# A change to a kernel

A Trainium2 kernel in raw Bass. Each change is traced through the code before it is run; then its result is given, and at the end why.

## The kernel

This version passes the check below. Parts that the changes do not touch are left out, as marked.

~~~python
from contextlib import ExitStack
import numpy as np
import concourse.bass as bass
from concourse import mybir
F32 = mybir.dt.float32
I32 = mybir.dt.int32
BF16 = mybir.dt.bfloat16
FP16 = mybir.dt.float16
U16 = mybir.dt.uint16
ALU = mybir.AluOpType
ACT = mybir.ActivationFunctionType
AX = mybir.AxisListType
P = 128
N = 3125
D = 256
# ... lines 16 to 25 left out
RING = 5
NB = -(-(E // PAIR + NT) // (TWO * RING)) * RING
# ... lines 28 to 36 left out
SPAN = 512
# ... lines 38 to 44 left out
def at(tensor, t, width):
    if isinstance(t, int):
        return tensor[:, t * width:(t + 1) * width]
    return tensor[:, bass.ds(t * width, width)]
# ... lines 49 to 64 left out
    def __init__(self, eng, sem, base=0):
        self.eng, self.sem, self.base, self.n = eng, sem, base, 0
# ... lines 67 to 82 left out
    def ps(self, name, shape, dtype=F32):
        return self.ctx.enter_context(self.nc.psum_tensor(f"{self.name}_{name}", shape, dtype))
    def sem(self, name):
        self.sems.append(self.nc.alloc_semaphore(f"{self.name}_{name}"))
        return self.sems[-1]
# ... lines 88 to 94 left out
        self.before = s.sb("before", [P, P])
# ... lines 96 to 142 left out
        self.ps = s.ps("turn", [P, 2, 512])
# ... lines 144 to 204 left out
def setup(net):
    nc = net.nc
    with ExitStack() as ctx:
# ... lines 208 to 216 left out
        def _(sp):
# ... lines 218 to 223 left out
            sp.dma_start(tokens.rearrange("p (n c) -> p n c", c=512),
                         net.zeros[:, :].unsqueeze(1).to_broadcast([P, tokens.shape[1] // 512, 512])).then_inc(net.tokens_cleared, 16)
# ... lines 226 to 266 left out
        t["ps"] = s.ps("ps_sums", [P, 2, 512])
# ... lines 268 to 345 left out
class CellNumbering:
# ... lines 347 to 349 left out
    ROWS = EC // PARTS
# ... lines 351 to 361 left out
        self.before = s.sb("cell_before", [P, P], BF16)
# ... lines 363 to 366 left out
        self.hot = [s.sb(f"cell_hot{b}", [P, self.COLUMNS * KEYS], BF16) for b in range(2)]
# ... lines 368 to 387 left out
        self.ps = s.ps("cell_ps", [P, 2, 512])
# ... lines 389 to 403 left out
        bank = self.ps if c < 4 else self.t["ps"]
# ... lines 405 to 448 left out
        link(dve.tensor_copy(self.count[:, :], t["ps"][:, 1, 0:CELLS]))
# ... lines 450 to 518 left out
    def tensor(self, pe, net):
# ... lines 520 to 550 left out
        for j in range(EC):
# ... lines 552 to 556 left out
            own = self.ident[0:self.ROWS, row:row + 1].to_broadcast([self.ROWS, P])
# ... lines 558 to 560 left out
            pe.matmul(out, own, at(self.upto_low, i, CELLS), start=False, stop=True).then_inc(self.run_ready, 1)
# ... lines 562 to 642 left out
def l0_gnn_nodes(net):
# ... lines 644 to 649 left out
    with ExitStack() as ctx:
# ... lines 651 to 662 left out
        ps = s.ps("ps", [P, 2, 512])
# ... lines 664 to 672 left out
        def _(sp):
# ... lines 674 to 679 left out
            for to in (net.by_src, net.by_dst):
                sp.dma_start(to.records.rearrange("(p n t) r -> p n (t r)", p=P, t=BLANKS),
                             blank[to.key][:, :].unsqueeze(1).to_broadcast([P, ST // BLANKS, BLANKS * to.width])).then_inc(to.blanked, 16)
# ... lines 683 to 756 left out
class Gather:
    def __init__(self, s, net, placed, table, width, lo):
# ... lines 759 to 769 left out
        self.pool_tick = s.sem("pool_tick")
# ... lines 771 to 781 left out
    def gather_batch(self, pool, q, b):
        pool.wait_ge(self.hot_ready, q + 1)
        pool.wait_ge(self.rows_free, q + 1)
        pool.sem_inc(self.pool_tick, 1)
        for k in range(BATCH):
            pool.indirect_dma_start(at(self.rows[b], k, self.width), None, self.table,
                                    bass.IndirectOffsetOnAxis(self.idx[b][:, k:k + 1], 0)).then_inc(self.rows_loaded[b], 16)
# ... lines 789 to 800 left out
    def hot(self, eng, q, i, b, tick=None):
        eng.wait_ge(self.rec_loaded[b], i * 16 + 16)
        eng.wait_ge(self.hot_free, q + 1)
        if tick is not None:
            eng.sem_inc(tick, 1)
            eng.tensor_copy(self.idx[b][:, :], self.column(b, self.placed.far))
            for k in range(BATCH):
                ins = eng.tensor_scalar(at(self.onehot[b], k, P), self.net.columns[:, :], self.column(b, self.placed.near, k),
                                        None, ALU.is_equal)
            ins.then_inc(self.hot_ready, 1)
            return
        eng.tensor_copy(self.idx[b][:, :], self.column(b, self.placed.far))
        mark_nodes(eng, self.net, self.onehot[b], self.column(b, self.placed.near)).then_inc(self.hot_ready, 1)
    def wait_rows(self, eng, i, b):
        eng.wait_ge(self.rows_loaded[b], i * 16 * BATCH + 16 * BATCH)
def skewed(eng, *stages, ring=RING, total=NB):
    deepest = max(lag for lag, _ in stages)
    assert deepest <= ring and total % ring == 0
    def alone(t):
        for lag, step in stages:
            q = t - lag
            if 0 <= q < total:
                step(q, q // ring, q % ring)
    for t in range(ring):
        alone(t)
    with eng.Fori(0, total // ring - 1) as j:
        for u in range(ring):
            for lag, step in stages:
                b = (u - lag) % ring
                i = j + 1 if u >= lag else j
                step(i * ring + b, i, b)
    for t in range(total, total + deepest):
        alone(t)
# ... lines 834 to 839 left out
        ins = pe.matmul(ps[:, lo:lo + n], net.zeros[:, 0:P], net.zeros[:, 0:n], start=opens, stop=not opens)
    return ins
BESIDE = EC // NB * NB
def l0_gnn_edges(net):
# ... lines 844 to 846 left out
    with ExitStack() as ctx:
# ... lines 848 to 861 left out
        total = [s.sb(f"total{k}", [P, D]) for k in range(TWO)]
# ... lines 863 to 865 left out
        ps_s = s.ps("ps_s", [P, TWO, 512])
# ... lines 867 to 879 left out
        total_ready = s.sem("total_ready")
# ... lines 881 to 905 left out
        def _(dve):
# ... lines 907 to 916 left out
            dve.sem_inc(total_ready, TWO)
# ... lines 918 to 928 left out
            def message(q, i, b):
                g.wait_rows(dve, i, b)
                for k in range(TWO):
# ... lines 932 to 934 left out
                    dve.tensor_tensor(tiled(at(shifted, k, 2 * D), D), tiled(ps_w[:, k, 0:2 * D], D),
                                      bf2[:, :].unsqueeze(1).to_broadcast([P, 2, D]), ALU.add).then_inc(shifted_ready, 1)
# ... lines 937 to 944 left out
            def add(q, i, b):
                for k in range(TWO):
                    n = q * TWO + k
                    dve.wait_ge(summed, n + 1)
                    dve.wait_ge(total_ready, n + TWO)
                    dve.wait_ge(flushed, n + 1)
                    dve.scalar_tensor_tensor(total[k][:, :], total[1 - k][:, :], g.placed.keep[:, bass.ds(n, 1)],
                                             ps_s[:, k, 0:D], ALU.mult, ALU.add).then_inc(total_ready, 1)
            skewed(dve, (1, clamp), (0, lambda q, i, b: g.hot(dve, q, i, b)), (2, message), (1, hide), (3, add))
        @block.tensor
        def _(pe):
# ... lines 956 to 981 left out
            def add(q, i, b):
                for k in range(TWO):
                    n = q * TWO + k
                    pe.wait_ge(msg_ready, n + TWO + 1)
                    pe.wait_ge(total_ready, n + 1)
                    for m in range(2):
                        ins = pe.matmul(ps_s[:, k, 0:D], at(g.onehot[b], 2 * k + m, P), at(msg[b], 2 * k + m, D),
                                        start=m == 0, stop=m == 1)
                    ins.then_inc(summed, 1)
                pe.wait_ge(summed, q * TWO + TWO)
                pe.sem_inc(g.hot_free, 1)
            skewed(pe, (1, hide), (2, filter), (0, turn), (3, add))
        @block.scalar
        def _(act):
# ... lines 996 to 1008 left out
            def flush(q, i, b):
                for k in range(TWO):
                    n = q * TWO + k
                    blk = block_of(act, g.placed, n)
                    act.wait_ge(total_ready, n + TWO + 1)
# ... lines 1014 to 1088 left out
            def add(t, i, b):
                dve.wait_ge(updates, UN + t + 1)
                dve.wait_ge(biased, t + 1)
                dve.tensor_tensor(at(net.x, t, D), at(net.x, t, D), ps_m[:, THIRD[b], 0:D], ALU.add).then_inc(added, 1)
# ... lines 1093 to 1146 left out
def moe_front(net, name, logits, router, keeps_tokens=False, xT=None, xn=None):
    nc, a = net.nc, net.a
    by_expert = router.shape[0] == EXPERTS
    with ExitStack() as ctx:
# ... lines 1151 to 1154 left out
        ps = s.ps("ps", [P, 3, 512])
# ... lines 1156 to 1161 left out
        pool_tick = s.sem("pool_tick")
# ... lines 1163 to 1172 left out
        def _(pool):
            pool.sem_inc(copied, UN)
            with pool.Fori(0, NI) as i:
                for k in range(UN):
                    t = i * UN + k
                    if xn is not None:
                        pool.wait_ge(f.normed, t + 1)
                        pool.sem_inc(pool_tick, 1)
# ... lines 1181 to 1183 left out
                    pool.sem_inc(pool_tick, 1)
# ... lines 1185 to 1188 left out
        def _(dve):
# ... lines 1190 to 1213 left out
            skewed(dve, (0, normalize), (1, keep), (3, logit), ring=UN, total=NT)
        @block.tensor
        def _(pe):
# ... lines 1217 to 1227 left out
            skewed(pe, (0, lambda t, i, k: f.turn(pe, net, t, k)), (1, project), ring=UN, total=NT)
# ... lines 1229 to 1240 left out
def over_experts(t):
    return t[:, :].unsqueeze(2).to_broadcast([P, NT, EXPERTS])
# ... lines 1243 to 1255 left out
def choose(kind):
    def stage(net, name, logits, bias, mix):
        nc = net.nc
        with ExitStack() as ctx:
# ... lines 1260 to 1270 left out
            total = s.sb("total", [P, NT])
            top = s.sb("top", [P, NT])
            ps = s.ps("ps", [P, 2, 512])
# ... lines 1274 to 1280 left out
            if to:
# ... lines 1282 to 1286 left out
                slot = s.sb("slot", [P, NT])
# ... lines 1288 to 1314 left out
            def _(dve):
# ... lines 1316 to 1321 left out
                else:
                    dve.wait_ge(loaded, 16)
                    link(dve.tensor_tensor(by_expert(lg), by_expert(logits),
                                           bias_row[:, :].unsqueeze(1).to_broadcast([P, NT, EXPERTS]), ALU.add))
# ... lines 1326 to 1344 left out
                def place(onehot, places, into):
                    link(dve.tensor_tensor(score[:, :], onehot[:, :], places[:, :], ALU.mult))
                    link(dve.tensor_reduce(slot[:, :], by_expert(score), AX.X, ALU.add))
                    link(dve.tensor_copy(into, slot[:, :]))
# ... lines 1349 to 1381 left out
                if to:
# ... lines 1383 to 1403 left out
                    link(dve.tensor_tensor(by_expert(rest), by_expert(ahead),
                                           start[:, :].unsqueeze(1).to_broadcast([P, NT, EXPERTS]), ALU.add))
# ... lines 1406 to 1412 left out
def moe_bias(net, name, mix, bias, acc):
    nc = net.nc
    with ExitStack() as ctx:
        s = net.scope(name + "b", ctx)
        rows = s.sb("rows", [EXPERTS, D])
        own = [s.sb(f"own{b}", [P, EXPERTS]) for b in range(UN)]
        ownT = [s.sb(f"ownT{b}", [EXPERTS, P]) for b in range(UN)]
        ps_t = s.ps("ps_t", [EXPERTS, 3, 512])
        ps = s.ps("ps", [P, 3, 512])
# ... lines 1422 to 1434 left out
        def _(dve):
            dve.sem_inc(added, UN)
            def take(t, i, b):
                dve.wait_ge(turned, t + 1)
                dve.sem_inc(dve_tick, 1)
                dve.tensor_copy(own[b][:, :], at(mix, t, EXPERTS)).then_inc(taken, 1)
            def add(t, i, b):
                dve.wait_ge(biases, UN + t + 1)
                dve.tensor_tensor(at(acc, t, D), at(acc, t, D), ps[:, THIRD[b], 0:D], ALU.add).then_inc(added, 1)
            skewed(dve, (0, take), (3, add), ring=UN, total=NT)
        @block.tensor
        def _(pe):
# ... lines 1447 to 1449 left out
            def turn(t, i, b):
# ... lines 1451 to 1453 left out
                pe.transpose(ps_t[:, THIRD[b], 0:P], own[b][:, :], net.ident[:, :]).then_inc(turned, 1)
# ... lines 1455 to 1458 left out
            skewed(pe, (0, turn), (1, weigh), ring=UN, total=NT)
        @block.scalar
        def _(act):
# ... lines 1462 to 1466 left out
            skewed(act, (0, keep), ring=UN, total=NT)
def moe_experts(net, name, xT, mix, acc, layers, last):
# ... lines 1469 to 1472 left out
    H = starts[-1]
    assert all(n % 4 == 0 for n in halves)
    with ExitStack() as ctx:
# ... lines 1476 to 1483 left out
        own = [[s.sb(f"own{l}_{v}", [P, widths[l + 1]]) for v in range(min(2, len(vs)))]
               for l, (_, vs, _) in enumerate(layers)]
        ps_h = s.ps("ps_h", [P, 4, 512])
        ps_y = s.ps("ps_y", [P, 4, 512])
# ... lines 1488 to 1523 left out
        def _(pe):
# ... lines 1525 to 1530 left out
            def expert(i, e, b):
                pe.wait_ge(w_loaded[b], i * WL + WL)
                pe.sem_inc(pe_tick, 1)
                with pe.Fori(0, NI) as g:
# ... lines 1535 to 1549 left out
                    for j in range(UN):
# ... lines 1551 to 1556 left out
                        for k in range(widths[-1]):
                            ins = pe.matmul(ps_y[:, j % 4, 0:D], hT[-1][:, k * GROUP + j * P:k * GROUP + (j + 1) * P],
# ... lines 1559 to 1564 left out
        def _(act):
# ... lines 1566 to 1571 left out
            with act.Fori(0, EXPERTS // 2) as i:
                for b in range(2):
# ... lines 1574 to 1576 left out
                    copies = [act.activation(own[l][v][:, :], at(vec[l][v], e, widths[l + 1]), ACT.Copy)
                              for l in range(len(layers)) for v in range(len(own[l]))]
# ... lines 1579 to 1581 left out
                    with act.Fori(0, NI) as g:
                        q = e * NI + g
                        for l, (_, vs, func) in enumerate(layers):
# ... lines 1585 to 1587 left out
                            for c in range(halves[l]):
                                half, m = divmod(c, widths[l + 1])
                                act.wait_ge(products, q * H + starts[l] + c + 1)
                                act.activation(hT[l][:, m * GROUP + half * PART:m * GROUP + (half + 1) * PART],
                                               ps_h[:, c % 4, 0:PART], func,
                                               bias=own[l][0][:, m:m + 1],
                                               scale=own[l][1][:, m:m + 1] if len(vs) > 1 else 1.0)\
                                    .then_inc(active, 1)
        @block.vector
        def _(dve):
# ... lines 1598 to 1617 left out
            with dve.Fori(0, EXPERTS) as e:
                with dve.Fori(0, NI) as g:
                    for j in range(UN):
# ... lines 1621 to 1624 left out
                        dve.scalar_tensor_tensor(at(acc, t, D), ps_y[:, j % 4, 0:D], at(mix, t * EXPERTS + e, 1),
                                                 at(acc, t, D), ALU.mult, ALU.add).then_inc(mixed, 1)
SLICE = 2 * P
class Counting:
    EACH = 12
    HOTS = 3
    HALF = PAIRS // 2
    def __init__(self, s, net, groups):
# ... lines 1633 to 1649 left out
        self.row_i = s.sb("row_i", [P, SPAN], I32)
        self.row_far = s.sb("row_far", [P, SPAN], FP16)
        self.row_near = s.sb("row_near", [P, P], BF16)
        self.hot_near = [s.sb(f"hot_near{b}", [P, 2 * P], BF16) for b in range(self.HOTS)]
        self.hot_far = [s.sb(f"hot_far{b}", [P, 2 * SPAN], BF16) for b in range(self.HOTS)]
        self.total = [s.sb(f"total{b}", [P, SPAN], U16) for b in range(2 * self.EACH)]
        self.near_now = [s.sb(f"near_now{b}", [P, 2 * self.EACH]) for b in range(2)]
        self.far_now = [s.sb(f"far_now{b}", [P, 2 * self.EACH]) for b in range(2)]
        self.keep_now = [s.sb(f"keep_now{b}", [P, self.EACH]) for b in range(2)]
# ... lines 1659 to 1670 left out
        self.total_ready = s.sem("total_ready")
# ... lines 1672 to 1678 left out
    def prepare_pool(self, pool):
        pool.iota(self.item_i[:, :], pattern=[[1, self.run]], base=0, channel_multiplier=0).then_inc(self.iotas, 1)
        pool.iota(self.pair_i[:, :], pattern=[[self.HALF, 2]], base=0, channel_multiplier=1).then_inc(self.iotas, 1)
        pool.iota(self.row_i[:, :], pattern=[[1, SPAN]], base=0, channel_multiplier=0).then_inc(self.iotas, 1)
# ... lines 1683 to 1699 left out
    def prepare_vector(self, dve, ps):
# ... lines 1701 to 1725 left out
        dve.wait_ge(self.spread_out, 1)
        for m in range(2):
            link(dve.scalar_tensor_tensor(tiled(self.far[:, :], 2)[:, :, m], self.span[:, :], float(-SPAN), ps[:, 1 + 2 * m, 0:run],
                                          ALU.mult, ALU.add))
            link(dve.tensor_copy(tiled(self.near[:, :], 2)[:, :, m], ps[:, 2 + 2 * m, 0:run]))
    def start_tensor(self, pe):
        pe.sem_inc(self.item_summed, self.HOTS)
    def start_vector(self, dve):
        dve.sem_inc(self.total_ready, 1)
    def start_scalar(self, act):
        for n in range(2):
            act.sem_inc(self.total_stored[n], 16 * self.EACH)
    def take_scalars(self, dve, g, b):
        dve.tensor_copy(self.far_now[b][:, :], at(self.far, g, 2 * self.EACH)).then_inc(self.scalars_taken, 1)
        dve.tensor_copy(self.near_now[b][:, :], at(self.near, g, 2 * self.EACH)).then_inc(self.scalars_taken, 1)
        dve.tensor_copy(self.keep_now[b][:, :], at(self.keep, g, self.EACH)).then_inc(self.scalars_taken, 1)
        dve.wait_ge(self.scalars_taken, 3 * g + 3)
    def mark(self, dve, g, b, u):
        dve.wait_ge(self.item_summed, g * self.EACH + u + 1)
        for m in range(2):
            dve.tensor_scalar(at(self.hot_near[u % self.HOTS], m, P), self.row_near[:, :], at(self.near_now[b], u * 2 + m, 1),
                              None, ALU.is_equal)
            ins = dve.tensor_scalar(at(self.hot_far[u % self.HOTS], m, SPAN), self.row_far[:, :], at(self.far_now[b], u * 2 + m, 1),
                                    None, ALU.is_equal)
        ins.then_inc(self.marked, 1)
    def count(self, pe, ps, g, b, u):
        n = g * self.EACH + u
        pe.wait_ge(self.marked, n + 1)
        pe.wait_ge(self.total_ready, n + 1)
        for m in range(2):
            ins = pe.matmul(ps, at(self.hot_near[u % self.HOTS], m, P), at(self.hot_far[u % self.HOTS], m, SPAN), start=m == 0, stop=m == 1)
        ins.then_inc(self.item_summed, 1)
    def add(self, dve, ps, g, i, b, u):
        n = g * self.EACH + u
        slot = b * self.EACH + u
        dve.wait_ge(self.item_summed, n + self.HOTS + 1)
        dve.wait_ge(self.total_ready, n + 1)
        dve.wait_ge(self.total_stored[b], 16 * self.EACH * (i + 1))
        dve.scalar_tensor_tensor(self.total[slot][:, :], self.total[slot - 1][:, :], self.keep_now[b][:, u:u + 1], ps, ALU.mult, ALU.add)\
            .then_inc(self.total_ready, 1)
    def store(self, act, g, b, u):
        n = g * self.EACH + u
        act.wait_ge(self.total_ready, n + 2)
        act.dma_start(self.net.counts[bass.ds(n * P, P), :], self.total[b * self.EACH + u][:, :]).then_inc(self.total_stored[b], 16)
    def end_scalar(self, act):
        for n in range(2):
            act.wait_ge(self.total_stored[n], 16 * self.EACH * (self.groups // 2 + 1))
class Dispatch:
    def __init__(self, net, s, choices, groups, capacity):
        self.choices, self.groups, self.capacity = choices, groups, capacity
        self.slot_in = [s.sb(f"slot_in{c}", [P, NT], I32) for c in range(choices)]
# ... lines 1777 to 1799 left out
            ps = s.ps("ps", [P, 7, 512])
# ... lines 1801 to 1824 left out
def moe_groups(net, name, to, w1, b1, func, w2, b2, counting):
# ... lines 1826 to 1829 left out
    TILES = SLICE // P
    with ExitStack() as ctx:
# ... lines 1832 to 1834 left out
        rows = [s.sb(f"rows{b}", [P, TILES * D]) for b in range(2)]
        xT = [s.sb(f"xT{b}", [P, DC * SLICE]) for b in range(2)]
        hT = [s.sb(f"hT{b}", [P, FC * SLICE]) for b in range(2)]
        y = [s.sb(f"y{b}", [P, TILES * D]) for b in range(2)]
        b1_rows = s.sb("b1_rows", [EXPERTS * FC, P])
        b1_cols = s.sb("b1_cols", [P, EXPERTS * FC])
        b2_all = s.sb("b2_all", [P, EXPERTS * D])
        ps_t = s.ps("ps_t", [P, DC * SLICE])
        ps_h = s.ps("ps_h", [P, BANKS, 512])
        ps_y = s.ps("ps_y", [P, TILES, 512])
        if counting:
            ps_n = s.ps("ps_n", [P, 512])[:, :]
        loaded = s.sem("loaded")
        b1_turned = s.sem("b1_turned")
        b1_ready = s.sem("b1_ready")
        rows_loaded = [s.sem(f"rows_loaded{b}") for b in range(2)]
        w_in_loaded = [s.sem(f"w_in_loaded{b}") for b in range(2)]
        w_out_loaded = [s.sem(f"w_out_loaded{b}") for b in range(2)]
        turned = s.sem("turned")
        xT_ready = s.sem("xT_ready")
# ... lines 1855 to 1863 left out
        pool_tick = s.sem("pool_tick")
# ... lines 1865 to 1871 left out
        def _(sp):
# ... lines 1873 to 1881 left out
            def load_out(g, i, b):
                e = expert_of(sp, g)
                sp.wait_ge(outs, (g + 1) * TILES)
                sp.dma_start(w_out[b][:, :].rearrange("p (c n) -> p c n", c=FC), of_expert(w2, e)).then_inc(w_out_loaded[b], 16)
            skewed(sp, (0, load_in), (1, load_out), **run)
        @block.tensor
        def _(pe):
            pe.sem_inc(turned, 2)
            pe.sem_inc(hidden, 2 * BANKS)
            pe.sem_inc(outs, 2 * TILES)
# ... lines 1892 to 1894 left out
            turn_rows(pe, net, ps_y[:, 0, 0:EXPERTS * FC], b1_rows[:, :]).then_inc(b1_turned, 1)
            pe.wait_ge(b1_ready, 1)
            def turn(g, i, b):
# ... lines 1898 to 1900 left out
                for c in range(DC):
                    for t in range(TILES):
# ... lines 1903 to 1905 left out
            def hide(g, i, b):
                pe.wait_ge(w_in_loaded[b], i * 16 + 16)
                pe.wait_ge(xT_ready, g + 2)
                for n in range(BANKS):
                    pe.wait_ge(active, g * BANKS + n + 1)
                    for m in (2 * n, 2 * n + 1):
# ... lines 1912 to 1917 left out
                        if counting:
                            counting.count(pe, ps_n, g, b, m)
            def put_out(g, i, b, also):
                pe.wait_ge(w_out_loaded[b], i * 16 + 16)
                pe.wait_ge(active, (g + 2) * BANKS)
                for t in range(TILES):
                    pe.wait_ge(y_ready, g * TILES + t + 1)
                    for c in range(FC):
                        ins = pe.matmul(ps_y[:, t, 0:D], hT[b][:, c * SLICE + t * P:c * SLICE + (t + 1) * P], at(w_out[b], c, D),
# ... lines 1927 to 1931 left out
            def finish(g, i, b):
                def also(n):
                    if counting:
                        counting.count(pe, ps_n, g, b, FC + n)
# ... lines 1936 to 1943 left out
            skewed(pe, (1, hide), (0, turn), (1, finish), (2, last), **run)
        @block.scalar
        def _(act):
# ... lines 1947 to 1951 left out
            def activate(g, i, b):
                e = expert_of(act, g)
                act.wait_ge(outs, (g + 1) * TILES)
# ... lines 1955 to 1965 left out
            skewed(act, (0, activate), (1, store), **run)
# ... lines 1967 to 1969 left out
        def _(dve):
            dve.sem_inc(xT_ready, 1)
            dve.sem_inc(y_ready, TILES)
            dve.wait_ge(b1_turned, 1)
            dve.tensor_copy(b1_cols[:, :], ps_y[:, 0, 0:EXPERTS * FC]).then_inc(b1_ready, 1)
# ... lines 1975 to 1979 left out
            def put_out(g, i, b, also):
# ... lines 1981 to 1983 left out
                for t in range(TILES):
                    also(t)
                    dve.wait_ge(outs, (g + 2) * TILES + t + 1)
                    dve.tensor_tensor(at(y[b], t, D), ps_y[:, t, 0:D], at(b2_all, e, D), ALU.add).then_inc(y_ready, 1)
            def count(g, i, b, first, end):
                for u in range(first, end):
                    if u + 2 < counting.EACH:
                        counting.mark(dve, g, b, u + 2)
                    counting.add(dve, ps_n, g, i, b, u)
# ... lines 1993 to 1998 left out
            def finish(g, i, b):
# ... lines 2000 to 2002 left out
                if isinstance(g, int) and g == 0:
                    for t in range(TILES):
# ... lines 2005 to 2012 left out
            skewed(dve, (1, count_first), (0, keep), (1, finish), (2, last), **run)
        @block.gpsimd
        def _(pool):
            def store(g, i, b):
                pool.wait_ge(y_ready, (g + 2) * TILES)
                pool.sem_inc(pool_tick, 1)
# ... lines 2019 to 2023 left out
            skewed(pool, (0, store), **run)
def moe_combine(net, name, to):
    nc = net.nc
    LARGEST = float(np.finfo(np.float32).max)
    with ExitStack() as ctx:
# ... lines 2029 to 2042 left out
        def _(dve):
# ... lines 2044 to 2059 left out
            for i in range(NI):
                y, x = at(rows[0], i, UN * D), at(net.x, i, UN * D)
                dve.wait_ge(gathered[i], 16 * UN)
                link(dve.tensor_tensor(tiled(y, D), tiled(y, D), at(to.weight[0], i, UN).unsqueeze(2).to_broadcast([P, UN, D]), ALU.mult))
                for n, test in enumerate((lambda: dve.tensor_scalar(flag[:, :], y, LARGEST, None, ALU.is_gt),
# ... lines 2065 to 2067 left out
                    link(dve.copy_predicated(y, flag[:, :], fixed[:, n:n + 1].to_broadcast([P, UN * D])))
# ... lines 2069 to 2088 left out
def edge_means(net):
# ... lines 2090 to 2092 left out
    W = 17
    firsts = [sum(1 for a, _ in ATTR_PRODUCTS if a < n) for n in range(4)]
    with ExitStack() as ctx:
# ... lines 2096 to 2105 left out
        ps = s.ps("ps", [P, NT * W])
# ... lines 2107 to 2126 left out
        def repeated(ap, part):
            count = firsts[part + 1] - firsts[part]
            return ap.unsqueeze(2).to_broadcast([P, BATCH, count, 16])
        @block.sync
        def _(sp):
# ... lines 2132 to 2138 left out
            skewed(sp, (0, load), (4, keep))
# ... lines 2140 to 2142 left out
        def _(pe):
# ... lines 2144 to 2146 left out
            def add(q, i, b):
                blocks = [block_of(pe, placed, q * TWO + k) for k in range(TWO)]
                pe.wait_ge(onehot_ready, q + 1)
                for k in range(BATCH):
                    ins = pe.matmul(at(ps, blocks[k // 2], W), at(onehot[b], k, P), rec[b][:, k * n:k * n + W],
                                    start=False, stop=False)
                pe.wait_ge(third_ready, q + 1)
                pe.wait_ge(kept, q + 1)
                pe.sem_inc(pe_tick, 1)
                for k in range(BATCH):
                    ins = pe.transpose(at(ps_t[:, b, :], k, P), at(parts[b], k, P), ident[:, :])
                ins.then_inc(turned, 1)
            skewed(pe, (2, add))
            open_sums(net, pe, ps, False).then_inc(closed, 1)
        @block.scalar
        def _(act):
# ... lines 2163 to 2176 left out
            skewed(act, (0, first), (1, second), (3, keep))
# ... lines 2178 to 2180 left out
        def _(dve):
            link = Chain(dve, chain)
            dve.tensor_copy(ident[:, :], net.ident[:, :]).then_inc(ident_ready, 1)
            def hot(q, i, b):
                dve.wait_ge(loaded[b], i * 16 + 16)
                dve.wait_ge(turned, q + 1)
                mark_nodes(dve, net, onehot[b], tiled(rec[b][:, :], n)[:, :, placed.near - lo]).then_inc(onehot_ready, 1)
# ... lines 2188 to 2195 left out
            skewed(dve, (2, last), (1, take), (0, hot))
            dve.wait_ge(closed, 1)
            sums = tiled(ps[:, :], W)
            link(dve.tensor_scalar(found[:, :], sums[:, :, 16], 1.0, None, ALU.max))
            link(dve.reciprocal(found[:, :], found[:, :]))
            link(dve.tensor_tensor(tiled(net.mean16[:, :], 16), sums[:, :, 0:16],
                                   found[:, :].unsqueeze(2).to_broadcast([P, NT, 16]), ALU.mult))
# ... lines 2203 to 2206 left out
def gat_edges(net, name, heads, each, table, lo, logits_of, tops=None):
    nc = net.nc
    KH = BATCH * heads
    W = heads * (each + 1)
    UNITS = -(-heads // 2)
    FLUSH = 1 if tops is None else 2
    placed = net.by_dst
    with ExitStack() as ctx:
# ... lines 2215 to 2222 left out
        tile_top = s.sb("tile_top", [P, TWO * heads])
        top = s.sb("top", [P, RING * TWO * heads])
        shrink = [s.sb(f"shrink{b}", [P, TWO * heads]) for b in range(RING)]
        power = [s.sb(f"power{b}", [P, KH]) for b in range(RING)]
        weighted = s.sb("weighted", [P, BATCH * W])
        total = [s.sb(f"total{k}", [P, W]) for k in range(TWO)]
# ... lines 2229 to 2231 left out
        ps_s = s.ps("ps_s", [P, TWO, 512])
# ... lines 2233 to 2240 left out
        shrink_ready = s.sem("shrink_ready")
        spread_top = s.sem("spread_top")
        power_step = s.sem("power_step")
        shrunk = s.sem("shrunk")
        powered = s.sem("powered")
        weighted_ready = s.sem("weighted_ready")
        summed = s.sem("summed")
        total_ready = s.sem("total_ready")
        flushed = s.sem("flushed")
        act_tick = s.sem("act_tick")
        dve_tick = s.sem("dve_tick")
        logits = logits_of(s, g, ps_x, nodehot, logit, logit_ready, nodehot_ready)
        block = ctx.enter_context(nc.Block())
        by_head = lambda ap, n: ap.rearrange("p (h c) -> p h c", c=n)
        def top_at(b, k):
            return at(top, b * TWO + k, heads)
# ... lines 2257 to 2264 left out
        def _(dve):
            dve.memset(net.work[:, 0:NT * W], 0.0).then_inc(cleared, 1)
# ... lines 2267 to 2272 left out
            dve.sem_inc(total_ready, TWO)
# ... lines 2274 to 2277 left out
            def tops_of(k, h0):
                def step(q, i, b):
                    n = (q * TWO + k) * UNITS + h0 // 2
                    side = (k * UNITS + h0 // 2) % 2
# ... lines 2282 to 2284 left out
                    for h in range(h0, min(h0 + 2, heads)):
                        c = k * heads + h
# ... lines 2287 to 2291 left out
            def raise_first(q, i, b):
                n = q * TWO
                dve.wait_ge(topped, (n + 1) * UNITS + 2)
                dve.wait_ge(top_step, n + 1)
                dve.scalar_tensor_tensor(top_at(b, 0), top_at((b - 1) % RING, TWO - 1), fresh[:, bass.ds(n, 1)],
                                         at(tile_top, 0, heads), ALU.add, ALU.max).then_inc(top_step, 1)
            def raise_second(q, i, b):
                n = q * TWO
                dve.wait_ge(topped, (n + TWO) * UNITS + 2)
                dve.wait_ge(top_step, n + 2)
                dve.scalar_tensor_tensor(top_at(b, 1), top_at(b, 0), fresh[:, bass.ds(n + 1, 1)], at(tile_top, 1, heads),
                                         ALU.add, ALU.max).then_inc(top_step, 1)
                dve.scalar_tensor_tensor(at(shrink[b], 0, heads), top_at((b - 1) % RING, TWO - 1), fresh[:, bass.ds(n, 1)],
                                         top_at(b, 0), ALU.add, ALU.subtract).then_inc(shrink_ready, 1)
                dve.wait_ge(top_step, n + 3)
                dve.scalar_tensor_tensor(at(shrink[b], 1, heads), top_at(b, 0), fresh[:, bass.ds(n + 1, 1)], top_at(b, 1),
                                         ALU.add, ALU.subtract).then_inc(shrink_ready, 1)
            def fall(q, i, b):
# ... lines 2310 to 2312 left out
                dve.tensor_scalar(power[b][:, :], power[b][:, :], 0.0, None, ALU.min).then_inc(power_step, 1)
            def add(k):
                def step(q, i, b):
                    n = q * TWO + k
                    if k == 0:
                        dve.wait_ge(shrunk, q + 1)
                    dve.wait_ge(summed, n + TWO + 1)
                    dve.wait_ge(flushed, (n + 1) * FLUSH)
                    dve.wait_ge(total_ready, n + TWO)
                    for h in range(heads):
                        own = slice(h * (each + 1), (h + 1) * (each + 1))
                        ins = dve.scalar_tensor_tensor(total[k][:, own], total[1 - k][:, own], shrink[b][:, k * heads + h:k * heads + h + 1],
                                                       ps_s[:, k, own], ALU.mult, ALU.add)
                    ins.then_inc(total_ready, 1)
                return 4, step
            units = [tops_of(k, h0) for k in range(TWO) for h0 in range(0, heads, 2)]
            early, middle, late, hot = ((2, lambda q, i, b, part=part: part(dve, q, i, b)) for part in logits.vector_steps())
            ends = ((3, fall), add(0), late, add(1)) if UNITS > 1 else (late, (0, hot[1]), (3, fall), add(0), add(1))
            skewed(dve, *units[:UNITS + 1], (3, raise_first), *units[UNITS + 1:], early, (3, raise_second), middle, *ends)
        @block.tensor
        def _(pe):
            pe.sem_inc(g.hot_free, RING)
            pe.sem_inc(summed, TWO)
            logits.start_tensor(pe)
            def turn(q, i, b):
                pe.wait_ge(g.hot_ready, q + 1)
# ... lines 2339 to 2342 left out
            def turn_logits(k):
                def step(q, i, b):
                    pe.wait_ge(logit_ready, q + 1)
                    for h0 in range(0, heads, 2):
                        n = (q * TWO + k) * UNITS + h0 // 2
                        side = (k * UNITS + h0 // 2) % 2
                        pe.wait_ge(topped, n + 1)
                        for h in range(h0, min(h0 + 2, heads)):
                            for m in range(2):
                                c = (2 * k + m) * heads + h
                                lo = (h - h0) * PAIR + m * P
                                ins = pe.transpose(ps_row[:, side, lo:lo + P], logit[b][:, c:c + 1].to_broadcast([P, P]),
# ... lines 2355 to 2357 left out
            def add(q, i, b):
                for k in range(TWO):
                    n = q * TWO + k
                    pe.wait_ge(weighted_ready, n + 1)
                    pe.wait_ge(total_ready, n + 1)
                    for m in (2 * k, 2 * k + 1):
                        ins = pe.matmul(ps_s[:, k, 0:W], at(g.onehot[b], m, P), at(weighted, m, W), start=m == 2 * k, stop=m > 2 * k)
                    ins.then_inc(summed, 1)
            def spread(q, i, b):
                pe.wait_ge(shrink_ready, q * TWO + TWO)
                for m in range(BATCH):
                    ins = pe.matmul(at(ps_top, m, heads), at(nodehot[b], m, P), top_at(b, m // 2), start=True, stop=True)
# ... lines 2370 to 2372 left out
            skewed(pe, *([(3, turn_logits(1))] if UNITS > 1 else []), (4, add), (1, lambda q, i, b: logits.blocks(pe, q)), (3, spread),
                   (1, lambda q, i, b: logits.tensor(pe, q, i, b)), (2, turn_logits(0)),
                   *([(2, turn_logits(1))] if UNITS == 1 else []), (0, turn))
        @block.scalar
        def _(act):
# ... lines 2378 to 2387 left out
            def shrinks(q, i, b):
                act.wait_ge(shrink_ready, q * TWO + TWO)
                act.activation(shrink[b][:, :], shrink[b][:, :], ACT.Exp).then_inc(shrunk, 1)
            def weigh(q, i, b):
# ... lines 2392 to 2395 left out
                for k in range(TWO):
                    act.wait_ge(summed, q * TWO + k + 1)
                    for m in (2 * k, 2 * k + 1):
                        out = by_head(at(weighted, m, W), each + 1)
                        for h in range(heads):
                            lo = m * g.width + h * each
                            act.activation(out[:, h, 0:each], g.rows[b][:, lo:lo + each], ACT.Copy,
                                           scale=power[b][:, m * heads + h:m * heads + h + 1])
                        ins = act.activation(out[:, :, each], at(power[b], m, heads), ACT.Copy)
# ... lines 2405 to 2407 left out
            def flush(q, i, b):
                for k in range(TWO):
                    n = q * TWO + k
                    blk = block_of(act, placed, n)
                    act.wait_ge(total_ready, n + TWO + 1)
                    act.wait_ge(flushed, (n + TWO) * FLUSH)
                    act.sem_inc(act_tick, 1)
                    if tops is not None:
                        act.activation(at(tops, blk, heads), top_at(b, k), ACT.Copy).then_inc(flushed, 1)
                    act.activation(at(net.work, blk, W), total[k][:, :], ACT.Copy).then_inc(flushed, 1)
            skewed(act, (3, shrinks), (3, weigh), (0, turn), (4, flush))
class L1Logits:
    SLOPE = 0.2
    def __init__(self, net, xr, att, s, g, ps_x, nodehot, logit, logit_ready, nodehot_ready):
# ... lines 2422 to 2437 left out
        self.pool_tick = s.sem("e_pool_tick")
    def load(self, sp):
        sp.dma_start(self.we[:, :], self.net.a["L1_gnn_W_e"]).then_inc(self.loaded, 16)
        sp.wait_ge(self.split_step, 5)
        for n, (_, part) in enumerate(ATTR_PRODUCTS):
            sp.dma_start(self.we_parts[n * 16:(n + 1) * 16, :], self.we_part[part][:, :]).then_inc(self.parts_laid, 16)
    def load_batch(self, sp, q, b):
        sp.dma_start(self.attrT[b][:, :], self.net.attr_parts[bass.ds(q * P, P), :]).then_inc(self.attr_loaded[b], 16)
    def gather(self, pool):
        skewed(pool, (0, lambda q, i, b: self.g.hot(pool, q, i, b, self.pool_tick)), (0, lambda q, i, b: self.g.gather_batch(pool, q, b)),
               (2, lambda q, i, b: self.multiply(pool, q)))
    def hot(self, dve, q, i, b):
        pass
    def start_vector(self, dve):
        dve.sem_inc(self.x_read, TWO)
        dve.sem_inc(self.g.rec_free, RING)
        dve.wait_ge(self.loaded, 16)
        for n in range(3):
            dve.tensor_copy(self.we_part[n][:, :], self.we[:, :]).then_inc(self.split_step, 1)
            dve.wait_ge(self.split_step, 2 * n + 1)
            if n < 2:
# ... lines 2459 to 2462 left out
    def start_scalar(self, act):
        pass
# ... lines 2465 to 2478 left out
    def vector_steps(self):
        return self.vector_early, self.vector_middle, self.vector_late, self.hot
# ... lines 2481 to 2495 left out
    def multiply(self, pool, q):
        for k in range(TWO):
            e = tiled(self.e[k][:, :], D)
            pool.wait_ge(self.bent, q * TWO + k + 1)
            pool.sem_inc(self.pool_tick, 1)
            pool.tensor_tensor(e, e, self.att[:, :].unsqueeze(1).to_broadcast([P, 2, D]), ALU.mult).then_inc(self.times_att, 1)
# ... lines 2502 to 2506 left out
def l1_gnn(net):
    H, C = 4, 64
# ... lines 2509 to 2521 left out
def l1_nodes(net, xr, res, att, own_logit):
    nc, a = net.nc, net.a
    H, C = 4, 64
    W = H * (C + 1)
    table = net.table(D)
    with ExitStack() as ctx:
# ... lines 2528 to 2536 left out
        ps = s.ps("ps", [P, 3, 2 * 512])
# ... lines 2538 to 2559 left out
        def _(dve):
# ... lines 2561 to 2589 left out
            skewed(dve, (0, normalize), (3, join_right), (2, left), (3, bend), (2, right), (3, attend), (2, residual),
                   (3, reduce), (2, join_left), ring=UN, total=NT)
        @block.tensor
        def _(pe):
# ... lines 2594 to 2607 left out
            skewed(pe, (0, turn), (1, project), ring=UN, total=NT)
        @block.scalar
        def _(act):
# ... lines 2611 to 2617 left out
            skewed(act, (0, keep), ring=UN, total=NT)
def l1_finish(net, res, own_logit, top):
    nc = net.nc
    H, C = 4, 64
    W = H * (C + 1)
    with ExitStack() as ctx:
# ... lines 2624 to 2626 left out
        total = s.sb("total", [P, NT * H])
# ... lines 2628 to 2636 left out
        acc = net.work[:, 0:NT * W].rearrange("p (n c) -> p n c", c=C + 1)
        def every(t):
            return t[:, :].unsqueeze(2).to_broadcast([P, NT * H, C])
# ... lines 2640 to 2650 left out
        def _(dve):
# ... lines 2652 to 2662 left out
            heads = low[:, :].rearrange("p (n c) -> p n c", c=C)
            link(dve.tensor_tensor(heads, acc[:, :, 0:C], every(top), ALU.mult))
            link(dve.tensor_tensor(v, v, low[:, :], ALU.add))
            dve.wait_ge(xl_loaded, 16)
            link(dve.tensor_tensor(heads, xl[:, :].rearrange("p (n c) -> p n c", c=C), every(own_logit), ALU.mult))
# ... lines 2668 to 2675 left out
def gcn_dense(net, hs):
# ... lines 2677 to 2680 left out
    with ExitStack() as ctx:
        s = net.scope("l2d", ctx)
        counts = [s.sb(f"counts{b}", [P, SPAN], U16) for b in range(SLOTS_IN)]
        wide = [s.sb(f"wide{b}", [P, SPAN]) for b in range(WIDE)]
        diag = [s.sb(f"diag{b}", [P, P]) for b in range(2)]
        dinv_row = s.sb("dinv_row", [P, SPANS * SPAN])
        scaled = [s.sb(f"scaled{b}", [P, SPAN]) for b in range(2)]
        hT = [s.sb(f"hT{b}", [P, SPAN]) for b in range(2)]
# ... lines 2689 to 2691 left out
        ps = s.ps("ps", [P, 2, 512])
# ... lines 2693 to 2743 left out
        def _(pe):
# ... lines 2745 to 2767 left out
            def multiply(c, g, t, n, k):
                k_in = CONVS[c][0]
                lhsT = at(hs[c % 2], t, k_in)
                if t == 0 and n >= 2:
                    pe.wait_ge(span_scaled, n - 1)
                if g == 0 and c and t % 4 == 0:
                    pe.wait_ge(taken, (c - 1) * SPANS + t // 4 + 1)
                wait_cast(pe, k)
                pe.matmul(ps[0:k_in, n % 2, 0:width(g)], lhsT, wide[k % WIDE][:, 0:width(g)], start=t == 0, stop=False)\
                    .then_inc(multiplied, 1)
                if t == PROJECT and n:
                    project(n - 1)
                if t == NT - 1:
                    for j, own in enumerate(tiles(g)):
                        ins = pe.matmul(ps[0:k_in, n % 2, j * P:(j + 1) * P], at(hs[c % 2], own, k_in), net.ident[:, :],
                                        start=False, stop=own == tiles(g)[-1])
                    ins.then_inc(span_summed, 1)
            spans_of(multiply, lambda: project(len(CONVS) * SPANS - 1))
        @block.vector
        def _(dve):
# ... lines 2788 to 2792 left out
            def scale(n):
# ... lines 2794 to 2799 left out
                dve.tensor_tensor(scaled[n % 2][0:k_in, 0:width(g)], ps[0:k_in, n % 2, 0:width(g)],
                                  dinv_row[0:k_in, g * SPAN:g * SPAN + width(g)], ALU.mult).then_inc(span_scaled, 1)
# ... lines 2802 to 2824 left out
        def _(pool):
            for c in range(len(CONVS)):
                if c == 1:
                    pool.wait_ge(loaded, 112)
                    pool.tensor_tensor(tiled(net.x[:, :], D), tiled(net.x[:, :], D),
                                       last_bias[:, :].unsqueeze(1).to_broadcast([P, NT, D]), ALU.add).then_inc(biased, 1)
# ... lines 2831 to 2834 left out
        def _(act):
            for g in range(SPANS):
                act.wait_ge(diag_used, tiles(g)[-1] + 1)
                act.activation(dinv_row[:, g * SPAN:g * SPAN + width(g)], ps_p[:, g % 4 // 2, g % 2 * 512:g % 2 * 512 + width(g)], ACT.Copy)\
# ... lines 2839 to 2871 left out
def gcn_nodes(net, name, out, weights):
    nc, a = net.nc, net.a
    n = a[weights].shape[1]
    with ExitStack() as ctx:
# ... lines 2876 to 2878 left out
        ps = s.ps("ps", [P, 3, 512])
# ... lines 2880 to 2887 left out
        def _(dve):
# ... lines 2889 to 2895 left out
            skewed(dve, (0, start), (3, take_out), ring=UN, total=NT)
        @block.tensor
        def _(pe):
# ... lines 2899 to 2907 left out
            skewed(pe, (0, lambda t, i, k: f.turn(pe, net, t, k, D, pe_tick)), (1, project), ring=UN, total=NT)
# ... lines 2909 to 2919 left out
class L3Logits:
# ... lines 2921 to 2927 left out
    def load(self, sp):
        pass
    def load_batch(self, sp, q, b):
        pass
    def gather(self, pool):
        self.g.gather(pool)
    def hot(self, dve, q, i, b):
        self.g.hot(dve, q, i, b)
    def start_vector(self, dve):
        dve.sem_inc(self.g.rec_free, RING)
    def start_tensor(self, pe):
        pass
    def start_scalar(self, act):
        pass
    def blocks(self, pe, q):
        pass
    def tensor(self, pe, q, i, b):
        pass
    def vector_steps(self):
        return self.vector_early, self.vector_middle, self.vector_late, self.hot
# ... lines 2948 to 2972 left out
def l3_nodes(net, wide):
    nc, a = net.nc, net.a
    W = D + 1
    table = net.table(W)
    with ExitStack() as ctx:
# ... lines 2978 to 2988 left out
        h = s.sb("h", [P, NT * W])
# ... lines 2990 to 2993 left out
        ps = s.ps("ps", [P, 3, 512])
# ... lines 2995 to 3007 left out
        def _(sp):
# ... lines 3009 to 3015 left out
            for i in range(NI):
                sp.wait_ge(h_ready, (2 + i) * UN)
                sp.dma_start(node_rows(table, i * UN, UN), tiled(at(h, i, UN * W), W)).then_inc(stored, 16)
            sp.wait_ge(stored, NI * 16)
        @block.vector
        def _(dve):
# ... lines 3022 to 3039 left out
            def attend(t, i, k):
                dve.wait_ge(biased, UN + t + 1)
                dve.sem_inc(dve_tick, 1)
                dve.tensor_copy(h[:, bass.ds(t * W, D)], at(held, k, D))
                dve.tensor_tensor_reduce(at(prod, k, D), at(held, k, D), attn[:, :], 1.0, 0.0,
                                         ALU.mult, ALU.add, dot[:, k:k + 1]).then_inc(dotted, 1)
            def finish(t, i, k):
                dve.wait_ge(dotted, t + 1)
                dve.tensor_scalar(h[:, bass.ds(t * W + D, 1)], dot[:, k:k + 1], const[:, :], None, ALU.add).then_inc(h_ready, 1)
# ... lines 3049 to 3076 left out
def l3_finish(net):
    nc = net.nc
    W = D + 1
# ... lines 3080 to 3126 left out
~~~

## The check

Each version is built for the chip and then run in the instruction-level simulator with its race detector on. The run must end, and the outputs must be finite and agree with the reference within bounds. A version can fail by a data race, a semaphore race, a deadlock, NaN or inf, wrong values, a read of memory that it has not written, or a refusal by the build. The simulator fills memory that was never written with NaN and refuses most reads of bytes that still belong to an earlier tile. The race detector takes semaphore waits and drains, with what follows from them, as order. Queue order serves between TensorE's matmuls and transposes, except in the row-tile case below; on another engine it does not order a compute instruction's write after an earlier compute instruction's read, whatever the distance. It also counts as data races, when nothing orders them, two engines on one PSUM bank and 32-partition quadrant, reads included; two matmuls from different row tiles of one tiling mode into one bank and quadrant; and two Pool instructions in which different Q7 cores both read or both write the same 16 partitions, the cores being counted from each operand's start partition. A wait on an engine's compute instruction covers its earlier compute instructions. Most reads of SBUF or PSUM bytes last written under another tensor's name are refused, padding included.

## Change 1, to the kernel above

~~~diff
--- before.py
+++ after.py
@@ -1731,7 +1731,7 @@
     def start_tensor(self, pe):
         pe.sem_inc(self.item_summed, self.HOTS)
     def start_vector(self, dve):
-        dve.sem_inc(self.total_ready, 1)
+        dve.sem_inc(self.total_ready, 2)
     def start_scalar(self, act):
         for n in range(2):
             act.sem_inc(self.total_stored[n], 16 * self.EACH)
@@ -1753,19 +1753,19 @@
         pe.wait_ge(self.marked, n + 1)
         pe.wait_ge(self.total_ready, n + 1)
         for m in range(2):
-            ins = pe.matmul(ps, at(self.hot_near[u % self.HOTS], m, P), at(self.hot_far[u % self.HOTS], m, SPAN), start=m == 0, stop=m == 1)
+            ins = pe.matmul(ps[:, u % 2, :], at(self.hot_near[u % self.HOTS], m, P), at(self.hot_far[u % self.HOTS], m, SPAN), start=m == 0, stop=m == 1)
         ins.then_inc(self.item_summed, 1)
     def add(self, dve, ps, g, i, b, u):
         n = g * self.EACH + u
         slot = b * self.EACH + u
         dve.wait_ge(self.item_summed, n + self.HOTS + 1)
-        dve.wait_ge(self.total_ready, n + 1)
+        dve.wait_ge(self.total_ready, n + 2)
         dve.wait_ge(self.total_stored[b], 16 * self.EACH * (i + 1))
-        dve.scalar_tensor_tensor(self.total[slot][:, :], self.total[slot - 1][:, :], self.keep_now[b][:, u:u + 1], ps, ALU.mult, ALU.add)\
+        dve.scalar_tensor_tensor(self.total[slot][:, :], self.total[slot - 1][:, :], self.keep_now[b][:, u:u + 1], ps[:, u % 2, :], ALU.mult, ALU.add)\
             .then_inc(self.total_ready, 1)
     def store(self, act, g, b, u):
         n = g * self.EACH + u
-        act.wait_ge(self.total_ready, n + 2)
+        act.wait_ge(self.total_ready, n + 3)
         act.dma_start(self.net.counts[bass.ds(n * P, P), :], self.total[b * self.EACH + u][:, :]).then_inc(self.total_stored[b], 16)
     def end_scalar(self, act):
         for n in range(2):
@@ -1841,9 +1841,12 @@
         b2_all = s.sb("b2_all", [P, EXPERTS * D])
         ps_t = s.ps("ps_t", [P, DC * SLICE])
         ps_h = s.ps("ps_h", [P, BANKS, 512])
-        ps_y = s.ps("ps_y", [P, TILES, 512])
         if counting:
-            ps_n = s.ps("ps_n", [P, 512])[:, :]
+            ps_y = s.ps("ps_y", [P, TILES * D])[:, :].rearrange("p (t d) -> p t d", t=TILES)
+            ps_n = s.ps("ps_n", [P, 2, 512])
+        else:
+            ps_y = s.ps("ps_y", [P, TILES, 512])
+            ps_n = None
         loaded = s.sem("loaded")
         b1_turned = s.sem("b1_turned")
         b1_ready = s.sem("b1_ready")
~~~

### Trace

1. The diff, hunk by hunk.
 - `start_vector`: the preset of `total_ready` goes from 1 to 2.
 - `count`: the matmul pair writes `ps[:, u % 2, :]` in place of `ps`.
 - `add`: waits for `total_ready` at n + 2 and reads `ps[:, u % 2, :]`.
 - `store`: waits for `total_ready` at n + 3.
 - `moe_groups` with counting: `ps_y` becomes a `[P, TILES * D]` PSUM tensor viewed as (t d), and `ps_n` becomes `[P, 2, 512]`. Without counting `ps_y` keeps its shape and `ps_n` is None.

2. `total_ready` arithmetic. The preset is 2 and each `add` gives 1.
 - `add` for n waits for n + 2, so adds 0 to n-1 are done. For n = 0 the preset alone meets it; for n = 1 the wait is 3, which needs add 0. The read of `self.total[slot - 1]` is therefore still after its write.
 - `store` for n waits for n + 3, which needs adds 0 to n. For n = 0 that is 3, reached by add 0.
 - `count` for n waits for n + 1: n = 0 and n = 1 pass on the preset, and n = 2 needs 3, so add 0. In general add n-2 is done.
 All of these increments beyond the preset come from the vector queue, so no second producer can satisfy a wait early.

3. Is the slot rule right for the two `ps_n` banks? `EACH` is 12, which is even, so u % 2 equals n % 2 across groups: n = 11 uses bank 1, and n = 12 (u = 0) uses bank 0. Count n writes the bank last read by add n-2, and its wait covers that add. Count n+1 can run while add n reads, but in the other 2 KiB bank, since 512 fp32 fill one bank. The two banks are disjoint and the rotation holds.

4. Do the `hot_near` and `hot_far` rings survive the looser count? `mark` waits for `item_summed` at n + 1 with a preset of 3 (`HOTS`), so for n = 3 it needs count 0 finished, which frees slot 0. `count` waits for `marked` at n + 1. Neither wait depends on the preset that moved. `add` waits for `item_summed` at n + 4, so count n is done. This closes.

5. Does a cycle appear? `count` waits for less than before relative to the adds, and `add` and `store` wait for the same events as before. No deadlock follows.

6. Operands. `ps[:, u % 2, :]` is a `[P, 512]` fp32 output and the moving operand is `SPAN` = 512 columns, one bank. The vector add has one PSUM tensor input, which the Trainium skill's PSUM page allows. `ps_y[:, 0, 0:EXPERTS * FC]` must fit the 256 columns of t = 0 to stay within that tile; the values of `EXPERTS` and `FC` are not printed, but the whole view is a legal 512 columns in any case if the count is at most 256.

7. PSUM space. `ps_y` falls from TILES = 256 / 128 = 2 banks to 2 * 256 * 4 = 2048 bytes, one bank. `ps_n` rises from one to two. The sum is unchanged.

8. So both tiles of `ps_y` now lie in one bank: t = 0 in columns 0 to 255, t = 1 in columns 256 to 511, on all 128 partitions. Which engines touch that bank, and are they ordered? PE writes with
 `pe.wait_ge(y_ready, g * TILES + t + 1)` and then matmuls into `ps_y[:, t, 0:D]`. DVE reads after `dve.wait_ge(outs, (g + 2) * TILES + t + 1)` and increments `y_ready`.
 Group 0 by hand: the `outs` preset is 2 * TILES = 4 and the `y_ready` preset is 2.
 - PE t = 0: needs `y_ready` 1, passes. It writes columns 0 to 255, and `outs` becomes 5.
 - DVE t = 0: needs 0 + 4 + 1 = 5, passes, and reads `ps_y[:, 0, 0:D]`.
 - PE t = 1: needs `y_ready` 2, met by the preset. It writes `ps_y[:, 1, 0:D]` in the same bank.
 Nothing in these waits holds PE t = 1 until DVE t = 0 has read.
 Group 1: PE t = 1 needs `y_ready` 4, met by both adds of group 0; DVE t = 0 of group 1 would bring 5. The same pair is open on every trip.

9. Could counting order the pair indirectly? The `also` calls on PE are partly unseen (lines 1927 to 1931), but a count waits only for `marked` at n + 1 and `total_ready` at n + 1. On DVE, `also(t)` stands before the wait on `outs`, so the work of `also(0)` precedes the read of t = 0; only work of `also(1)` or later follows that read. PE would have to wait, before its first t = 1 matmul, for a mark or an add from `also(1)`. The change loosens counting to add n-2, and marks run two ahead, so such an edge is less likely than before. The lines that would settle exactly which counts fall at t = 0 are left out; no printed line supplies the edge.

10. The other direction: PE t = 0 of group g + 1 needs `y_ready` (g + 1) * 2 + 1, which with preset 2 covers only DVE t = 0 of group g. DVE t = 1 of group g could still read the bank. Until the last group, `hide` for g + 2 comes first in `skewed` and issues counts whose later `total_ready` waits need adds of group g + 2, which follow DVE's `put_out` of g. That direction is probably closed.

11. Accumulation bits. A `start` matmul at t = 1 clears bits over the bank, including t = 0. The t = 0 group has issued all its c matmuls by then, and only bits are cleared, not data, so the values of t = 0 remain. No wrong sum follows from this alone.

12. Weighing. The `ps_n` rotation, the presets and the hot rings hold. The fault is the packed `ps_y`: a TensorE write to t = 1 and a VectorE read of t = 0 share one bank and all four quadrants with no wait between them. The Trainium skill's PSUM page says disjoint columns of one bank still collide, and the check counts it as a race. It is met in the first counting group. The forecast is a data race on the `ps_y` bank, with the unseen `also` placement as the only doubt.

Verdict before the run: it fails with a data race (chance of passing: 7 in 100).

### Result

The version failed with a data race.

~~~text
PsumBankConflict: PSUM bank conflict (core 0): DVE READ(l1fg_ps_y) and the earlier PE WRITE(l1fg_ps_y) both use PSUM bank 5, partitions 0-31, and nothing orders them: the earlier instruction is PE instruction #9681 and engine DVE is only synchronized with PE instructions through #9671.
Prior Instruction I-17018 :  PE Matmult out=[dt.float32@l1fg_ps_y_set+256:[[512, 128], [1, 256]]] in=[dt.float32@l1fg_w_out0_set+1792:[[2048, 128], [1, 256]], dt.float32@l1fg_hT0_set+1920:[[2048, 128], [1, 128]]] start_tensor_calc=False stop_tensor_calc=True tile_size=(128, 128) tile_position=(0, 0)  update:S[l1fg_outs]++1
Current Instruction I-18260 : DVE TensorTensor out=[dt.float32@l1fg_y0_set:[[512, 128], [1, 256]]] in=[dt.float32@l1fg_ps_y_set:[[512, 128], [1, 256]], dt.float32@l1fg_b2_all_set:R[DVE_tmp_18265][[2048, 128], [1, 256]]] op=AluOpType.add  update:S[l1fg_y_ready]++1
~~~

## Trying a fix

Step 8 found this: PE instruction #9681 is the t = 1 product at l1fg_ps_y+256, and DVE's t = 0 read is ordered behind PE only through #9671. With one bank for both tiles, PE needs `y_ready` through the previous tile's read, one count later than its wait.

~~~diff
--- before.py
+++ after.py
@@ -1925,5 +1925,5 @@
                 pe.wait_ge(active, (g + 2) * BANKS)
                 for t in range(TILES):
-                    pe.wait_ge(y_ready, g * TILES + t + 1)
+                    pe.wait_ge(y_ready, g * TILES + t + (TILES if counting else 1))
                     for c in range(FC):
                         ins = pe.matmul(ps_y[:, t, 0:D], hT[b][:, c * SLICE + t * P:c * SLICE + (t + 1) * P], at(w_out[b], c, D),
~~~

With preset 2, waiting for g * 2 + t + 2 covers every earlier tile's read, across groups as well, so the shared bank alternates between PE and DVE. Space is unchanged, and the form without counting keeps its wait. The risk is a cycle: DVE's `also(0)` must not need a count that PE issues after the new wait. The message's #9671, ten before #9681, makes that unlikely, though the call sites are left out. Chance of passing: 84 in 100.

The patched version passed the check.

The pass confirms that the stronger wait removes the conflict and closes no cycle; the patched version was not run on a chip. It cures the fault with the order that one bank needs. It gives up the overlap of the t = 1 products with the read of t = 0, also holds the t = 0 products of a group until the read of t = 1 of the group before, and keeps both `ps_n` banks. The forecast's view that a cycle was unlikely guessed at left-out `also` call sites. No other printed place needs the mend.

## Why change 1 failed

The deciding rule is in the Trainium skill's PSUM page and the check: engines are kept apart by bank and quadrant, not by address. The page measures collisions of a TensorE write with a VectorE read on trn2, so a chip can be harmed when the two overlap in time; this kernel was not run on one. Before the change each t had its own bank, so a wait for the same tile's previous read was enough.

The trace in hindsight. The forecast was right, by the right cause. Step 8 decided it.

Step 9 rested on the left-out lines around `also`; the result settles that doubt, since no count ordered the pair. Step 10's "probably closed" leaned on unseen count placement, and the message names only the other direction. In the patched version that direction no longer rests on counts: PE's wait at t = 0 of a group covers both reads of the group before. Step 6 left `EXPERTS * FC` open; the row lengths of 2048 in the message for `b2_all` (`EXPERTS * D`) and `hT` (`FC * SLICE`) make both factors 8, so the 64 columns fit the tile. The `ps_n` rotation of steps 2 to 4 recounts correctly, and the patched version keeps it and passes.

To carry over. When PSUM tiles are packed into one bank to free space, recheck every per-tile handshake: a wait that covers only its own tile does not order another engine's access to the neighbouring tile in that bank and quadrant.
